# A change to a kernel

A Trainium2 kernel in Tile for eight cores. Each change is traced through the code before it is run; then its result is given, and at the end why.

## The inputs

From the reference program:

~~~python
kernel_name = 'mk_adaln_ffn_d1_seqx_r2_156cc9'
~~~

The reference program's inputs, by name, type and shape, before any split over the cores:

~~~text
x: bfloat16 [8, 512, 1024]
cond_1: bfloat16 [8, 1]
L0_cond_Wq: bfloat16 [1024, 1024]
L0_cond_Wk: bfloat16 [1024, 1024]
L0_cond_Wv: bfloat16 [1024, 1024]
L0_cond_Wo: bfloat16 [1024, 1024]
L0_ffn_weight: bfloat16 [1024, 1024]
L0_ffn_bias: bfloat16 [1024]
~~~

## The kernel

This version passes the check below.

~~~python
import concourse.bass as bass
from concourse import mybir
from concourse.libnrt import PhysicalAddress, get_dma_mask_from_physical
from concourse.masks import make_identity
from contextlib import ExitStack
BF = mybir.dt.bfloat16
F32 = mybir.dt.float32
I32 = mybir.dt.int32
ALU = mybir.AluOpType
ACTF = mybir.ActivationFunctionType
AX = mybir.AxisListType
ENG = mybir.EngineType
GROUPS = [list(range(8))]
CHIP = ("core_a", "core_b", "hbm")
MAGIC = 12582912.0
OFF = [0, 512, 1024, 896]
PIECES = [(0, 0, 1024), (1, 0, 1024), (2, 0, 512), (2, 512, 512), (3, 0, 512), (3, 512, 256), (3, 768, 256)]
L_LO, L_HI = 1e-10, 1e10
LOCAL = 3
def input_shard_spec():
    return {
        "x": (CHIP, None, None),
        "cond_1": (CHIP, None),
        "L0_cond_Wk": (CHIP, None),
        "L0_cond_Wv": (CHIP, None),
        "L0_cond_Wo": (CHIP, None),
        "L0_ffn_weight": (CHIP, None),
    }
def kernel(tc, ins, outs):
    nc = tc.nc
    out = outs[0]
    x_d = ins["x"]
    wq_d = ins["L0_cond_Wq"]
    with ExitStack() as es:
        def sb(name, bufs=1, **kw):
            return es.enter_context(tc.tile_pool(name=name, bufs=bufs, **kw))
        cst = sb("const")
        big = sb("big")
        pp = sb("pp")
        wts = sb("wts", 5)
        mid = sb("mid", 3)
        psg = es.enter_context(tc.tile_pool(name="psg", bufs=2, space=bass.MemoryType.PSUM))
        es.enter_context(tc.manual_schedule(engines={ENG.PE, ENG.DVE, ENG.Activation, ENG.Pool}))
        esA = ExitStack()
        early = esA.enter_context(tc.tile_pool(name="early", bufs=1))
        psA = ExitStack()
        psa = psA.enter_context(tc.tile_pool(name="psa", bufs=6, space=bass.MemoryType.PSUM))
        def gtile(name, shape=(128, 512), dt=F32):
            return psg.tile(list(shape), dt, name=name, tag="g")
        x_sb = big.tile([128, 4, 1024], BF, name="x_sb")
        SRC = {1: "L0_cond_Wk", 2: "L0_cond_Wv", 3: "L0_cond_Wo", 4: "L0_ffn_weight"}
        nat = [early.tile([128, 1024], BF, name=f"nat{i}") for i in range(5)]
        wqn = [early.tile([128, 1024], BF, name=f"wqn{j}") for j in range(LOCAL)]
        def load_shard(i, eng):
            eng.dma_start(nat[i][:], ins[SRC[i]][:, :])
        load_shard(1, nc.sync)
        nc.scalar.dma_start(x_sb[:, 0, :], x_d[0, 0:128, :])
        nc.sync.dma_start(x_sb[:, 1, :], x_d[0, 128:256, :])
        nc.scalar.dma_start(x_sb[:, 2, :], x_d[0, 256:384, :])
        nc.sync.dma_start(x_sb[:, 3, :], x_d[0, 384:512, :])
        nc.sync.dma_start(wqn[0][:], wq_d[0:128, :])
        nc.sync.dma_start(wqn[1][:], wq_d[128:256, :])
        pid = nc.sync.partition_id()
        nc.sync.dma_start(nat[0][:], wq_d[bass.ds(pid * 128, 128), :])
        nc.sync.dma_start(wqn[2][:], wq_d[256:384, :])
        cond_bc = cst.tile([128, 1], BF, name="cond_bc")
        bias_bc = cst.tile([128, 1024], BF, name="bias_bc")
        warm = cst.tile([128, 512], BF, name="warm")
        nc.vector.memset(warm[:], 0.0)
        ident = cst.tile([128, 128], BF, name="ident")
        make_identity(nc, ident[:])
        ones = cst.tile([128, 128], F32, name="ones")
        nc.vector.memset(ones[:], 1.0)
        scale = cst.tile([128, 1], F32, name="scale")
        magic = cst.tile([128, 1], F32, name="magic")
        nc.vector.memset(magic[:], MAGIC)
        v_sb = big.tile([128, 4, 16, 65], BF, name="v_sb")
        nc.gpsimd.memset(v_sb[:, :, :, 64:65], 1.0)
        nc.gpsimd.dma_start(cond_bc[:], ins["cond_1"][:, :].broadcast_to([128, 1]))
        cmask = cst.tile([128, 512], BF, name="cmask")
        nc.gpsimd.memset(cmask[:], 0.0)
        nc.gpsimd.affine_select(
            out=cmask[:, 384:512], in_=cmask[:, 384:512], pattern=[[-1, 128]], compare_op=ALU.is_ge, fill=-3e38,
            base=0, channel_multiplier=1,
        )
        junk = cst.tile([128, 1], F32, name="junk")
        nc.scalar.activation(junk[:], ones[:, 0:1], ACTF.Exp)
        pwm = gtile("pwm")
        for i in range(7):
            nc.tensor.matmul(pwm[:], lhsT=warm[:, 0:128], rhs=warm[:], start=True, stop=True)
        x_t = mid.tile([128, 8, 512], BF, name="x_t", tag="m")
        w_all = [wts.tile([128, 8, 1024], BF, name=f"w_all{i}", tag="w") for i in range(5)]
        w_t = [early.tile([128, 1024], BF, name=f"w_t{i}") for i in range(5)]
        wq_l = [early.tile([128, 1024], BF, name=f"wq_l{j}") for j in range(LOCAL)]
        def transpose8(dst, src, eng, pt):
            for d in range(8):
                nc.tensor.transpose(pt[:, d * 128:(d + 1) * 128], src[:, d * 128:(d + 1) * 128], ident[:])
            eng(dst, pt[:].rearrange("p (d f) -> p d f", d=8))
        def trA(dst, src, eng):
            transpose8(dst, src, eng, psa.tile([128, 1024], BF, name="ptA", tag="a"))
        def trG(dst, src, eng):
            transpose8(dst, src, eng, gtile("pt", (128, 1024), BF))
        def dve(dst, src):
            nc.vector.tensor_copy(dst, src)
        def act(dst, src):
            nc.scalar.copy(dst, src)
        def v8(ap):
            return ap.rearrange("p (d f) -> p d f", d=8)
        q_t = mid.tile([128, 8, 512], BF, name="q_t", tag="m")
        k_t = mid.tile([128, 8, 512], BF, name="k_t", tag="m")
        def proj_t(dst, w, j):
            pq = gtile("pq")
            for d in range(8):
                nc.tensor.matmul(pq[:], lhsT=w[:, d * 128:(d + 1) * 128], rhs=x_t[:, d, :], start=(d == 0), stop=(d == 7))
            nc.vector.tensor_copy(dst[:, j, :], pq[:])
        asum8 = cst.tile([1, 8], F32, name="asum8")
        alpha = cst.tile([128, 1], F32, name="alpha")
        asum = cst.tile([128, 1], F32, name="asum")
        asum1 = cst.tile([1, 1], F32, name="asum1")
        asum_tot = cst.tile([1, 1], F32, name="asum_tot")
        half = cst.tile([128, 2], F32, name="half")
        p_t = pp.tile([128, 8, 2, 1280], BF, name="p_t", offset=0)
        def K(j):
            proj_t(k_t, w_all[1][:, j, :], j)
        def Q(j):
            proj_t(q_t, wq_l[j] if j < LOCAL else w_all[0][:, j, :], j)
        with tc.collective(
            replica_groups=GROUPS, shared_outs=[*[w[:] for w in w_all], asum8[:]], sems=6,
        ) as cc:
            recv = cc.sems
            def w_send(i):
                inc = cc.remote_dma_broadcast_einops(
                    w_all[i][:], w_t[i][:], remote_sem=recv[i], repeat="R p f -> S p R f"
                )
                cc.wait_inc(recv[i], inc, acquire=[w_all[i][:]])
            trA(v8(w_t[1]), nat[1], act)
            w_send(1)
            for t in range(4):
                trA(x_t[:, :, t * 128:(t + 1) * 128], x_sb[:, t, :], act if t == 1 else dve)
            trA(v8(wq_l[0]), wqn[0], act)
            trA(v8(wq_l[1]), wqn[1], dve)
            nc.vector.tensor_scalar(scale[:], cond_bc[:], 4.0, 0.125, ALU.min, ALU.mult)
            Q(0)
            trA(v8(w_t[0]), nat[0], act)
            w_send(0)
            load_shard(4, nc.gpsimd)
            load_shard(2, nc.gpsimd)
            load_shard(3, nc.gpsimd)
            nc.gpsimd.dma_start(bias_bc[:], ins["L0_ffn_bias"][:].unsqueeze(0).broadcast_to([128, 1024]))
            trA(v8(wq_l[2]), wqn[2], act)
            Q(1)
            Q(2)
            nc.vector.tensor_reduce(asum[:], nat[4][:], AX.X, ALU.add, apply_absolute_value=True)
            K(0)
            K(1)
            ps_a = gtile("ps_a")
            nc.tensor.matmul(ps_a[0:1, 0:1], lhsT=asum[:], rhs=ones[:, 0:1], start=True, stop=True)
            nc.vector.tensor_copy(asum1[:], ps_a[0:1, 0:1])
            inc = cc.remote_dma_broadcast_einops(
                asum8[:], asum1[:], remote_sem=recv[5], repeat="R p f -> S p (R f)"
            )
            cc.wait_inc(recv[5], inc, acquire=[asum8[:]])
            psA.close()
            psS = ExitStack()
            pss = psS.enter_context(
                tc.tile_pool(name="pss", bufs=3, space=bass.MemoryType.PSUM, reuse_waits="tile")
            )
            def stile(name):
                return pss.tile([128, 2, 512], F32, name=name, tag="s")
            def scores(j):
                for blocks in ((0,), (1, 3), (2,)):
                    s = stile("s")
                    c = 0
                    for kb in blocks:
                        n = 512 - 128 * kb
                        for i in range(2):
                            nc.tensor.matmul(
                                s[:, i, c:c + n],
                                lhsT=k_t[64 * i:64 * i + 64, j, kb * 128:(kb + 1) * 128],
                                rhs=q_t[64 * i:64 * i + 64, j, kb * 128:512],
                                start=True, stop=True,
                            )
                        c += n
                    o = OFF[blocks[0]]
                    nc.scalar.activation(p_t[:, j, :, o:o + c], s[:, :, 0:c], ACTF.Exp, scale=scale[:])
                    for kb in blocks:
                        o = OFF[kb]
                        nc.gpsimd.affine_select(
                            out=p_t[:, j, :, o:o + 128], in_=p_t[:, j, :, o:o + 128],
                            pattern=[[0, 2], [1, 128]], compare_op=ALU.is_ge, fill=0.0, base=0, channel_multiplier=-1,
                        )
            scores(0)
            K(2)
            trG(v8(w_t[2]), nat[2], dve)
            w_send(2)
            scores(1)
            trG(v8(w_t[3]), nat[3], dve)
            w_send(3)
            for j in range(3, 8):
                Q(j)
                if j == 5:
                    nc.vector.tensor_reduce(asum_tot[:], asum8[:], AX.X, ALU.add)
                    ps_b = gtile("ps_b")
                    nc.tensor.matmul(ps_b[:, 0:1], lhsT=ones[0:1, :], rhs=asum_tot[:], start=True, stop=True)
                    nc.vector.tensor_scalar(alpha[:], ps_b[:, 0:1], 1.0 / (1024.0 * 1024.0), 1e-5, ALU.mult, ALU.max)
                    nc.vector.tensor_scalar(half[:, 0:1], alpha[:], 0.5, None, ALU.mult)
                    nc.vector.tensor_scalar(half[:, 1:2], alpha[:], -0.5, None, ALU.mult)
                    nc.vector.tensor_scalar(w_t[4][:], nat[4][:], half[:, 1:2], None, ALU.is_lt)
                    nc.vector.scalar_tensor_tensor(
                        nat[4][:], nat[4][:], half[:, 0:1], w_t[4][:], ALU.is_gt, ALU.subtract
                    )
                K(j)
                scores(j - 1)
                if j == 6:
                    trG(v8(w_t[4]), nat[4], dve)
                    w_send(4)
        esA.close()
        late = sb("late", reuse_waits="tile")
        a_nat = [late.tile([128, 16, 64], BF, name=f"a_nat{t}") for t in range(4)]
        l_all = cst.tile([128, 4, 16], F32, name="l_all")
        rl = cst.tile([128, 4, 16], F32, name="rl")
        def v_half(t, h):
            pv = gtile("pv")
            for d in range(8):
                nc.tensor.matmul(
                    pv[:], lhsT=x_t[:, d, t * 128:(t + 1) * 128],
                    rhs=w_all[2][:, 4 * h:4 * h + 4, d * 128:(d + 1) * 128], start=(d == 0), stop=(d == 7),
                )
            nc.vector.tensor_copy(
                v_sb[:, t, 8 * h:8 * h + 8, 0:64], pv[:].rearrange("p (h e) -> p h e", h=8)
            )
        def attend(t):
            for g in range(2):
                po = stile("po")
                pov = po[:, :, 0:260].rearrange("p b (h e) -> p b h e", h=4)
                for h8 in range(8):
                    h = 8 * g + h8
                    for kb in range(t + 1):
                        o = OFF[kb] + (t - kb) * 128
                        nc.tensor.matmul(
                            pov[:, h8 // 4, h8 % 4, :], lhsT=p_t[:, h // 2, h % 2, o:o + 128], rhs=v_sb[:, kb, h, :],
                            start=(kb == 0), stop=(kb == t),
                        )
                gs = slice(8 * g, 8 * g + 8)
                nc.vector.tensor_copy(l_all[:, t, gs].rearrange("p (b h) -> p b h", b=2), pov[:, :, :, 64])
                nc.vector.reciprocal(rl[:, t, gs], l_all[:, t, gs])
                nc.vector.tensor_tensor(
                    a_nat[t][:, gs, :].rearrange("p (b h) e -> p b h e", b=2), pov[:, :, :, 0:64],
                    rl[:, t, gs].rearrange("p (b h) -> p b h", b=2).unsqueeze(3).broadcast_to([128, 2, 4, 64]), ALU.mult,
                )
        v_half(0, 0)
        scores(7)
        for t in range(4):
            nc.gpsimd.tensor_tensor(x_sb[:, t, :], x_sb[:, t, :], bias_bc[:], ALU.add)
        v_half(0, 1)
        v_half(1, 0)
        v_half(1, 1)
        attend(0)
        v_half(2, 0)
        v_half(2, 1)
        attend(1)
        v_half(3, 0)
        v_half(3, 1)
        attend(3)
        a_t = mid.tile([128, 8, 512], BF, name="a_t", tag="m")
        def a_transpose(t, eng=act):
            trG(a_t[:, :, t * 128:(t + 1) * 128], a_nat[t][:].rearrange("p h e -> p (h e)"), eng)
        attend(2)
        a_transpose(0)
        a_transpose(1)
        a_transpose(3)
        good = cst.tile([128, 64], F32, name="good")
        cnt = cst.tile([128, 1], F32, name="cnt")
        lf = l_all[:].rearrange("p t h -> p (t h)")
        nc.vector.tensor_scalar(good[:], lf, L_HI, None, ALU.is_lt)
        nc.vector.scalar_tensor_tensor(good[:], lf, L_LO, good[:], ALU.is_gt, ALU.mult, accum_out=cnt[:])
        flag = cst.tile([1, 1], I32, name="flag")
        a_transpose(2)
        psS.close()
        pw = [[None] * 2 for _ in range(4)]
        psw = es.enter_context(tc.tile_pool(name="psw", bufs=1, space=bass.MemoryType.PSUM, reuse_waits="tile"))
        def wo_mm(t, h, e0=0, e1=8):
            if pw[t][h] is None:
                pw[t][h] = psw.tile([128, 512], F32, name="pw", tag="w", bufs=4)
            for e in range(e0, e1):
                nc.tensor.matmul(
                    pw[t][h][:], lhsT=a_t[:, e, t * 128:(t + 1) * 128],
                    rhs=w_all[3][:, 4 * h:4 * h + 4, e * 128:(e + 1) * 128], start=(e == 0), stop=(e == 7),
                )
        wo_mm(0, 0)
        ps_f = gtile("ps_f")
        nc.tensor.matmul(ps_f[0:1, 0:1], lhsT=cnt[:], rhs=ones[:, 0:1], start=True, stop=True)
        nc.vector.tensor_scalar(flag[:], ps_f[0:1, 0:1], 8191.5, None, ALU.is_lt)
        wo_mm(0, 1)
        unsafe = nc.values_load(flag[0:1, 0:1], min_val=0, max_val=1)
        with tc.If(unsafe != 0):
            with tc.For_i(0, 8, 1) as j:
                qs = late.tile([128, 512], BF, name="qs")
                ks = late.tile([128, 512], BF, name="ks")
                vs = late.tile([128, 4, 2, 65], BF, name="vs")
                nc.vector.tensor_copy(qs[:].unsqueeze(1), q_t[:, bass.ds(j, 1), :])
                nc.vector.tensor_copy(ks[:].unsqueeze(1), k_t[:, bass.ds(j, 1), :])
                nc.vector.tensor_copy(vs[:], v_sb[:, :, bass.ds(j * 2, 2), :])
                for i in range(2):
                    hs = slice(64 * i, 64 * i + 64)
                    for t in range(4):
                        n = 128 * (t + 1)
                        ps = psw.tile([128, 512], F32, name="ps", tag="f", bufs=2)
                        nc.tensor.matmul(
                            ps[:, 0:n], lhsT=qs[hs, t * 128:n], rhs=ks[hs, 0:n], start=True, stop=True
                        )
                        s2 = late.tile([128, 512], F32, name="s2")
                        nc.vector.scalar_tensor_tensor(
                            s2[:, 0:n], ps[:, 0:n], scale[:], cmask[:, 512 - n:512], ALU.mult, ALU.add
                        )
                        nm = late.tile([128, 1], F32, name="nm")
                        nc.vector.tensor_reduce(nm[:], s2[:, 0:n], AX.X, ALU.max)
                        nc.vector.tensor_scalar(nm[:], nm[:], -1.0, None, ALU.mult)
                        pe = late.tile([128, 512], BF, name="pe")
                        nc.scalar.activation(pe[:, 0:n], s2[:, 0:n], ACTF.Exp, bias=nm[:])
                        pt = gtile("pte", (128, 512), BF)
                        for kb in range(t + 1):
                            ksl = slice(kb * 128, (kb + 1) * 128)
                            nc.tensor.transpose(pt[:, ksl], pe[:, ksl], ident[:])
                        pes = late.tile([128, 512], BF, name="pes")
                        nc.vector.tensor_copy(pes[:, 0:n], pt[:, 0:n])
                        po = psw.tile([128, 65], F32, name="pof", tag="f", bufs=2)
                        for kb in range(t + 1):
                            nc.tensor.matmul(
                                po[:], lhsT=pes[:, kb * 128:(kb + 1) * 128], rhs=vs[:, kb, i, :],
                                start=(kb == 0), stop=(kb == t),
                            )
                        rf = late.tile([128, 1], F32, name="rf")
                        nc.vector.reciprocal(rf[:], po[:, 64:65])
                        nc.vector.tensor_scalar(
                            a_nat[t][:, bass.ds(j * 2 + i, 1), :], po[:, 0:64].unsqueeze(1), rf[:], None, ALU.mult
                        )
            for t in range(4):
                a_transpose(t, dve)
            wo_mm(0, 0)
            wo_mm(0, 1)
        os_w = wts.tile([128, 8, 1024], BF, name="os_w", tag="w")
        rcv = [
            wts.tile([128, 8, 1024], BF, name="rcv0", tag="w"),
            wts.tile([128, 8, 1024], BF, name="rcv1", tag="w"),
            pp.tile([128, 8, 1024], BF, name="rcv2", offset=0),
            pp.tile([128, 8, 1024], BF, name="rcv3", offset=16384),
        ]
        qx = [None] * 4
        sc = [None] * 4
        mx = [None] * 4
        qx_t = [None] * 4
        pf = [[None] * 2 for _ in range(4)]
        def wo_max(t, h):
            if h == 0:
                mx[t] = late.tile([128, 2], F32, name="mx", bufs=2)
            nc.vector.tensor_reduce(mx[t][:, h:h + 1], pw[t][h][:], AX.X, ALU.max, apply_absolute_value=True)
        def quant(t):
            s = late.tile([128, 4], F32, name="sc", bufs=4)
            sc[t] = s
            nc.vector.tensor_tensor(s[:, 3:4], mx[t][:, 0:1], mx[t][:, 1:2], ALU.max)
            nc.vector.tensor_scalar(s[:, 0:1], s[:, 3:4], 1e-5, 1.0 / 127.0, ALU.max, ALU.mult)
            nc.vector.reciprocal(s[:, 1:2], s[:, 0:1])
            qx[t] = [late.tile([128, 512], BF, name=f"qx{i}", bufs=2) for i in range(2)]
            r = [late.tile([128, 512], F32, name=f"r{i}", bufs=2) for i in range(2)]
            nc.scalar.activation(r[0][:], pw[t][0][:], ACTF.Identity, scale=s[:, 1:2], bias=magic[:])
            nc.vector.tensor_scalar(r[1][:], pw[t][1][:], s[:, 1:2], MAGIC, ALU.mult, ALU.add)
            for i in range(2):
                nc.vector.tensor_scalar(qx[t][i][:], r[i][:], MAGIC, -128.0, ALU.subtract, ALU.max)
            nc.vector.tensor_tensor(s[:, 2:3], s[:, 0:1], alpha[:], ALU.mult)
        def tq(t, h):
            if h == 0:
                qx_t[t] = [late.tile([128, 4, 128], BF, name=f"qx_t{i}", bufs=2) for i in range(2)]
            pt = gtile("ptq", (128, 4, 128), BF)
            for e in range(4):
                nc.tensor.transpose(pt[:, e, :], qx[t][h][:, e * 128:(e + 1) * 128], ident[:])
            nc.vector.tensor_scalar(qx_t[t][h][:], pt[:], 127.0, None, ALU.min)
        def ffn(t, h, e0=0, e1=8):
            if e0 == 0:
                pf[t][h] = psw.tile([128, 512], F32, name="pf", tag="f", bufs=2)
            for e in range(e0, e1):
                nc.tensor.matmul(
                    pf[t][h][:], lhsT=qx_t[t][e // 4][:, e % 4, :],
                    rhs=w_all[4][:, 4 * h:4 * h + 4, e * 128:(e + 1) * 128], start=(e == 0), stop=(e == 7),
                )
            if e1 == 8:
                nc.vector.scalar_tensor_tensor(
                    os_w[:, t, h * 512:(h + 1) * 512], pf[t][h][:], sc[t][:, 2:3], x_sb[:, t, h * 512:(h + 1) * 512],
                    ALU.mult, ALU.add,
                )
        wo_max(0, 0)
        wo_max(0, 1)
        quant(0)
        wo_mm(1, 0)
        wo_max(1, 0)
        wo_mm(1, 1, 0, 4)
        tq(0, 0)
        wo_mm(1, 1, 4, 6)
        tq(0, 1)
        wo_mm(1, 1, 6, 8)
        wo_max(1, 1)
        quant(1)
        ffn(0, 0)
        ffn(0, 1, 0, 4)
        tq(1, 0)
        ffn(0, 1, 4, 6)
        tq(1, 1)
        ffn(0, 1, 6, 8)
        wo_mm(2, 0)
        wo_max(2, 0)
        wo_mm(2, 1)
        wo_max(2, 1)
        quant(2)
        ffn(1, 0)
        ffn(1, 1, 0, 4)
        tq(2, 0)
        ffn(1, 1, 4, 6)
        tq(2, 1)
        ffn(1, 1, 6, 8)
        ffn(2, 0)
        wo_mm(3, 0)
        wo_max(3, 0)
        wo_mm(3, 1)
        wo_max(3, 1)
        quant(3)
        ffn(2, 1)
        tq(3, 0)
        tq(3, 1)
        ffn(3, 0)
        for q in range(2):
            pq4 = psw.tile([128, 256], F32, name="pfq", tag="f", bufs=2)
            for e in range(8):
                nc.tensor.matmul(
                    pq4[:], lhsT=qx_t[3][e // 4][:, e % 4, :], rhs=w_all[4][:, 4 + 2 * q:6 + 2 * q, e * 128:(e + 1) * 128],
                    start=(e == 0), stop=(e == 7),
                )
            c = slice(512 + 256 * q, 768 + 256 * q)
            nc.vector.scalar_tensor_tensor(
                os_w[:, 3, c], pq4[:], sc[3][:, 2:3], x_sb[:, 3, c], ALU.mult, ALU.add,
            )
        with tc.collective(replica_groups=GROUPS, shared_outs=[r[:] for r in rcv], sems=len(PIECES)) as cc:
            for arm in tc.SwitchCoreId([ENG.Pool, ENG.SP], n=128):
                rank = arm.logical % 8
                chip = [PhysicalAddress.from_phys(arm.pa.phys - arm.pa.pnc + c, node_id=arm.node_id_4) for c in range(8)]
                root = next(p for p in chip if p.to_logical() == arm.logical - rank)
                if rank == 0:
                    cc.wait_entry_barrier(synchronizes=[r[:] for r in rcv])
                    total = sum(
                        get_dma_mask_from_physical(p.phys, root.phys).bit_count() for p in chip if p.phys != root.phys
                    )
                    for i, (t, c, n) in enumerate(PIECES):
                        nc.sync.dma_start(out[0, t * 128:(t + 1) * 128, c:c + n], os_w[:, t, c:c + n])
                        cc.wait_inc(cc.sems[i], total, acquire=[rcv[t][:, :, c:c + n]])
                        nc.sync.dma_start(
                            out[1:8, t * 128:(t + 1) * 128, c:c + n].rearrange("b p f -> p b f"), rcv[t][:, 1:8, c:c + n]
                        )
                else:
                    for i, (t, c, n) in enumerate(PIECES):
                        cc.remote_dma(
                            rcv[t][:, rank, c:c + n], os_w[:, t, c:c + n], remote_sem=cc.sems[i],
                            pid=root.pnc, routing_id=root.rid,
                            dma_engine_mask=get_dma_mask_from_physical(arm.pa.phys, root.phys),
                        )
~~~

## The check

Each version is built for the chip and then run in the instruction-level simulator with its race detector on. The run must end, and the outputs must be finite and agree with the reference within bounds. A version can fail by a data race, a semaphore race, a deadlock, NaN or inf, wrong values, a read of memory that it has not written, or a refusal by the build. The simulator fills memory that was never written with NaN and refuses most reads of bytes that still belong to an earlier tile. Tile gives a tile its slot at its first write; tiles of one tag take their slots in the order in which the code first writes them, while other ready work may be reordered; a deadlock over slots is found when the kernel is built.

## Change 1, to the kernel above

~~~diff
--- before.py
+++ after.py
@@ -150,16 +150,8 @@
             trA(v8(wq_l[2]), wqn[2], act)
             Q(1)
             Q(2)
-            nc.vector.tensor_reduce(asum[:], nat[4][:], AX.X, ALU.add, apply_absolute_value=True)
             K(0)
             K(1)
-            ps_a = gtile("ps_a")
-            nc.tensor.matmul(ps_a[0:1, 0:1], lhsT=asum[:], rhs=ones[:, 0:1], start=True, stop=True)
-            nc.vector.tensor_copy(asum1[:], ps_a[0:1, 0:1])
-            inc = cc.remote_dma_broadcast_einops(
-                asum8[:], asum1[:], remote_sem=recv[5], repeat="R p f -> S p (R f)"
-            )
-            cc.wait_inc(recv[5], inc, acquire=[asum8[:]])
             psA.close()
             psS = ExitStack()
             pss = psS.enter_context(
@@ -191,14 +183,21 @@
                         )
             scores(0)
             K(2)
-            trG(v8(w_t[2]), nat[2], dve)
-            w_send(2)
             scores(1)
-            trG(v8(w_t[3]), nat[3], dve)
-            w_send(3)
             for j in range(3, 8):
                 Q(j)
-                if j == 5:
+                if j == 3:
+                    nc.vector.tensor_reduce(asum[:], nat[4][:], AX.X, ALU.add, apply_absolute_value=True)
+                    ps_a = gtile("ps_a")
+                    nc.tensor.matmul(ps_a[0:1, 0:1], lhsT=asum[:], rhs=ones[:, 0:1], start=True, stop=True)
+                    nc.vector.tensor_copy(asum1[:], ps_a[0:1, 0:1])
+                    inc = cc.remote_dma_broadcast_einops(
+                        asum8[:], asum1[:], remote_sem=recv[5], repeat="R p f -> S p (R f)"
+                    )
+                    cc.wait_inc(recv[5], inc, acquire=[asum8[:]])
+                    trG(v8(w_t[2]), nat[2], dve)
+                    w_send(2)
+                if j == 7:
                     nc.vector.tensor_reduce(asum_tot[:], asum8[:], AX.X, ALU.add)
                     ps_b = gtile("ps_b")
                     nc.tensor.matmul(ps_b[:, 0:1], lhsT=ones[0:1, :], rhs=asum_tot[:], start=True, stop=True)
@@ -211,7 +210,10 @@
                     )
                 K(j)
                 scores(j - 1)
-                if j == 6:
+                if j == 3:
+                    trG(v8(w_t[3]), nat[3], dve)
+                    w_send(3)
+                if j == 7:
                     trG(v8(w_t[4]), nat[4], dve)
                     w_send(4)
         esA.close()
@@ -259,23 +261,22 @@
         v_half(2, 0)
         v_half(2, 1)
         attend(1)
+        a_t = mid.tile([128, 8, 512], BF, name="a_t", tag="m")
+        def a_transpose(t, eng=act, pt=None):
+            pt = gtile("pt", (128, 1024), BF) if pt is None else pt
+            transpose8(a_t[:, :, t * 128:(t + 1) * 128], a_nat[t][:].rearrange("p h e -> p (h e)"), eng, pt)
         v_half(3, 0)
+        a_transpose(0, pt=pss.tile([128, 1024], BF, name="pta", tag="s"))
         v_half(3, 1)
         attend(3)
-        a_t = mid.tile([128, 8, 512], BF, name="a_t", tag="m")
-        def a_transpose(t, eng=act):
-            trG(a_t[:, :, t * 128:(t + 1) * 128], a_nat[t][:].rearrange("p h e -> p (h e)"), eng)
         attend(2)
-        a_transpose(0)
-        a_transpose(1)
-        a_transpose(3)
+        a_transpose(1, pt=pss.tile([128, 1024], BF, name="pta", tag="s"))
         good = cst.tile([128, 64], F32, name="good")
         cnt = cst.tile([128, 1], F32, name="cnt")
         lf = l_all[:].rearrange("p t h -> p (t h)")
         nc.vector.tensor_scalar(good[:], lf, L_HI, None, ALU.is_lt)
         nc.vector.scalar_tensor_tensor(good[:], lf, L_LO, good[:], ALU.is_gt, ALU.mult, accum_out=cnt[:])
         flag = cst.tile([1, 1], I32, name="flag")
-        a_transpose(2)
         psS.close()
         pw = [[None] * 2 for _ in range(4)]
         psw = es.enter_context(tc.tile_pool(name="psw", bufs=1, space=bass.MemoryType.PSUM, reuse_waits="tile"))
@@ -287,7 +288,10 @@
                     pw[t][h][:], lhsT=a_t[:, e, t * 128:(t + 1) * 128],
                     rhs=w_all[3][:, 4 * h:4 * h + 4, e * 128:(e + 1) * 128], start=(e == 0), stop=(e == 7),
                 )
+        pw[0][0] = gtile("pw0")
         wo_mm(0, 0)
+        a_transpose(3)
+        a_transpose(2)
         ps_f = gtile("ps_f")
         nc.tensor.matmul(ps_f[0:1, 0:1], lhsT=cnt[:], rhs=ones[:, 0:1], start=True, stop=True)
         nc.vector.tensor_scalar(flag[:], ps_f[0:1, 0:1], 8191.5, None, ALU.is_lt)
@@ -352,22 +356,32 @@
         qx_t = [None] * 4
         pf = [[None] * 2 for _ in range(4)]
         def wo_max(t, h):
+            if mx[t] is None:
+                mx[t] = late.tile([128, 4], F32, name="mx", bufs=2)
+                sc[t] = late.tile([128, 4], F32, name="sc", bufs=4)
+            m, s = mx[t], sc[t]
+            nc.vector.tensor_reduce(
+                m[:, h:h + 1], pw[t][h][:], AX.X, ALU.max, apply_absolute_value=True
+            )
             if h == 0:
-                mx[t] = late.tile([128, 2], F32, name="mx", bufs=2)
-            nc.vector.tensor_reduce(mx[t][:, h:h + 1], pw[t][h][:], AX.X, ALU.max, apply_absolute_value=True)
+                nc.vector.tensor_scalar(s[:, 0:1], m[:, 0:1], 1e-5, 1.0 / 127.0, ALU.max, ALU.mult)
+            else:
+                nc.vector.scalar_tensor_tensor(s[:, 0:1], m[:, h:h + 1], 1.0 / 127.0, s[:, 0:1], ALU.mult, ALU.max)
         def quant(t):
-            s = late.tile([128, 4], F32, name="sc", bufs=4)
-            sc[t] = s
-            nc.vector.tensor_tensor(s[:, 3:4], mx[t][:, 0:1], mx[t][:, 1:2], ALU.max)
-            nc.vector.tensor_scalar(s[:, 0:1], s[:, 3:4], 1e-5, 1.0 / 127.0, ALU.max, ALU.mult)
+            s = sc[t]
             nc.vector.reciprocal(s[:, 1:2], s[:, 0:1])
             qx[t] = [late.tile([128, 512], BF, name=f"qx{i}", bufs=2) for i in range(2)]
             r = [late.tile([128, 512], F32, name=f"r{i}", bufs=2) for i in range(2)]
             nc.scalar.activation(r[0][:], pw[t][0][:], ACTF.Identity, scale=s[:, 1:2], bias=magic[:])
-            nc.vector.tensor_scalar(r[1][:], pw[t][1][:], s[:, 1:2], MAGIC, ALU.mult, ALU.add)
+            if len(pw[t]) == 2:
+                nc.vector.tensor_scalar(r[1][:], pw[t][1][:], s[:, 1:2], MAGIC, ALU.mult, ALU.add)
+            else:
+                for q in range(2):
+                    nc.vector.tensor_scalar(
+                        r[1][:, q * 256:(q + 1) * 256], pw[t][1 + q][:], s[:, 1:2], MAGIC, ALU.mult, ALU.add
+                    )
             for i in range(2):
                 nc.vector.tensor_scalar(qx[t][i][:], r[i][:], MAGIC, -128.0, ALU.subtract, ALU.max)
-            nc.vector.tensor_tensor(s[:, 2:3], s[:, 0:1], alpha[:], ALU.mult)
         def tq(t, h):
             if h == 0:
                 qx_t[t] = [late.tile([128, 4, 128], BF, name=f"qx_t{i}", bufs=2) for i in range(2)]
@@ -375,7 +389,9 @@
             for e in range(4):
                 nc.tensor.transpose(pt[:, e, :], qx[t][h][:, e * 128:(e + 1) * 128], ident[:])
             nc.vector.tensor_scalar(qx_t[t][h][:], pt[:], 127.0, None, ALU.min)
-        def ffn(t, h, e0=0, e1=8):
+            if h == 1:
+                nc.vector.tensor_tensor(sc[t][:, 2:3], sc[t][:, 0:1], alpha[:], ALU.mult)
+        def ffn(t, h, e0=0, e1=8, evac=True):
             if e0 == 0:
                 pf[t][h] = psw.tile([128, 512], F32, name="pf", tag="f", bufs=2)
             for e in range(e0, e1):
@@ -383,11 +399,13 @@
                     pf[t][h][:], lhsT=qx_t[t][e // 4][:, e % 4, :],
                     rhs=w_all[4][:, 4 * h:4 * h + 4, e * 128:(e + 1) * 128], start=(e == 0), stop=(e == 7),
                 )
-            if e1 == 8:
-                nc.vector.scalar_tensor_tensor(
-                    os_w[:, t, h * 512:(h + 1) * 512], pf[t][h][:], sc[t][:, 2:3], x_sb[:, t, h * 512:(h + 1) * 512],
-                    ALU.mult, ALU.add,
-                )
+            if e1 == 8 and evac:
+                ffn_out(t, h)
+        def ffn_out(t, h):
+            nc.vector.scalar_tensor_tensor(
+                os_w[:, t, h * 512:(h + 1) * 512], pf[t][h][:], sc[t][:, 2:3], x_sb[:, t, h * 512:(h + 1) * 512],
+                ALU.mult, ALU.add,
+            )
         wo_max(0, 0)
         wo_max(0, 1)
         quant(0)
@@ -420,12 +438,21 @@
         ffn(2, 0)
         wo_mm(3, 0)
         wo_max(3, 0)
-        wo_mm(3, 1)
-        wo_max(3, 1)
+        pw[3] = [pw[3][0]]
+        for q in range(2):
+            p = psw.tile([128, 256], F32, name="pwq", tag="w", bufs=4)
+            pw[3].append(p)
+            for e in range(8):
+                nc.tensor.matmul(
+                    p[:], lhsT=a_t[:, e, 384:512], rhs=w_all[3][:, 4 + 2 * q:6 + 2 * q, e * 128:(e + 1) * 128],
+                    start=(e == 0), stop=(e == 7),
+                )
+            wo_max(3, 1 + q)
         quant(3)
-        ffn(2, 1)
+        ffn(2, 1, evac=False)
         tq(3, 0)
         tq(3, 1)
+        ffn_out(2, 1)
         ffn(3, 0)
         for q in range(2):
             pq4 = psw.tile([128, 256], F32, name="pfq", tag="f", bufs=2)
~~~

### Trace

1. The diff, hunk by hunk.
- Hunk 1 removes the `asum` reduction, `ps_a`, the `asum8` broadcast and its wait from before `psA.close()`.
- Hunk 2 puts that block at j==3 with the `w_t[2]` transpose and send. The `asum_tot`/`alpha`/quantization block moves from j==5 to j==7.
- Hunk 3 sends `w_t[3]` at the end of j==3 and `w_t[4]` at the end of j==7.
- Hunk 4 moves `a_t` (tag "m", bufs 3) earlier and runs `a_transpose(0)` between `v_half(3, 0)` and `v_half(3, 1)`. Transposes 0 and 1 use `pss` tiles, tag "s".
- Hunk 5 puts `pw[0][0]` in tag "g" (2 banks) and runs transposes 3 and 2 after `wo_mm(0, 0)`.
- Hunk 6 widens `mx` to 4 columns, allocates `sc` in `wo_max`, and folds the maximum into `s[:, 0:1]`.
- Hunks 7 and 8 move `s[:, 2:3]` into `tq` and split out `ffn_out`.
- Hunk 9 splits `wo_mm(3, 1)` into two 256-column tiles and delays `ffn_out(2, 1)`.

2. `asum`: is `nat[4]` still raw at j==3? Its load stays after `w_send(0)`. Its only overwrite is the `scalar_tensor_tensor` in the j==7 block, so the reduction reads raw weights. `asum8` is sent at j==3 and read at j==7. `alpha` and `half` are written before the two compares that use `half`, and `trG(v8(w_t[4]), nat[4], dve)` follows at the end of the same trip. Each step has its producer ahead of it.

3. Sends: the order was 1, 0, sum, 2, 3, 4. Now 1 and 0 are untouched, the sum and 2 are at the start of j==3, 3 at its end, and 4 at j==7. The order is unchanged and semaphores 0..5 keep one use each. Does a core need a remote tile before sending its own share? Before the sum, PE needs `w_all[1]` for K and `w_all[0]` for Q(3), both sent by every core earlier. `alpha` needs `asum8`, sent at j==3. `w_all[2]`, `[3]` and `[4]` are first read after the loop. No cross-core cycle closes.

4. Score loop: `scores(1)` uses K(1) and Q(1). At j=3, `scores(2)` uses K(2) and Q(2); j=5 runs scores(4); j=7 runs scores(6), and `scores(7)` comes after the loop. At j=3 tag "g" goes through pq, `ps_a`, pt, pq, pt, each evacuated by a DVE copy ahead of the next DVE step that depends on it. Two slots suffice.

5. `a_t`: tag "m" has three slots, held by `x_t`, `q_t` and `k_t`. The last two are read inside the later `tc.If`, so only `x_t` can give up its slot. Its last reads are the matmuls of `v_half(3, 1)`, yet the first write of `a_t`, the ACT copy of `a_transpose(0)`, now stands before them in code. Is that a cycle?
The ACT copy must wait for the PE matmuls. PE runs eight transposes into `pta`, which needs only a slot of tag "s" and `a_nat[0]`, already written by `attend(0)`. PE then runs `v_half(3, 1)`, which needs a "g" slot freed by a DVE copy of an earlier `pv`. DVE has no step there that waits for this ACT copy. So PE reaches the last read of `x_t`, the slot frees, and ACT proceeds. The cycle would need one total order over all engines. Slots are given at first write while other ready work goes on, and the engines have separate streams, as the Trainium skill's architecture page says. The internals of `manual_schedule` are not printed, so a residue of doubt remains here.

6. `pta` in "s": [128,1024] bf16 is 2048 bytes, one bank of a two-bank slot. Transposes write their input dtype, as the Trainium skill's PSUM page allows. While the first `pta` waits, `attend(3)` has two other slots of the three, and the ACT copy does not depend on `attend(3)`. The second `pta` follows `attend(2)`; `psw` then reuses these banks after their tiles are released.

7. `pw0` in "g": it lives from `wo_mm(0, 0)` until `quant(0)`, past the `If`. Remaining users in order are pt for t=3, pt for t=2, `ps_f`, and, in the branch, each `pte` and four more pt. If slots were given by strict rotation, the pt of t=2 would want the slot of `pw0` and hang, because its reader on ACT stands later. Slots come from a free pool, so pt of t=2 takes the slot that pt of t=3 frees through the ACT copy. `ps_f` frees by the DVE flag write, `pte` by the copy to `pes`. One free slot serves them all serially. In the branch `wo_mm(0, 0)` finds `pw[0][0]` not None and overwrites it with start=True. `ptq` may take either slot later.

8. Data of `a_t`: `wo_mm(0, 0)` reads columns 0:128, written by `a_transpose(0)`. t=1 is written before, t=3 and t=2 after it, all ahead of `wo_mm(1, 0)`. The branch rewrites all four with `a_transpose(t, dve)`, whose `pt=None` leads to a `gtile`. Nothing is read unwritten.

9. Scale: h==0 gives max(m0,1e-5)/127 in `s[:, 0:1]`; h≥1 gives max(m_h/127, s0). This equals the former value, since the scaling is monotonic. `sc` has four slots for four tiles. `mx[2]` reuses the slot of `mx[0]`, last read in `wo_max(0, 1)`. For t=3, h=0,1,2 fills columns 0..2 of 4.

10. Tag "w", 4 slots: (0,1), (1,0), (1,1), (2,0) fill them. (2,1) needs (0,1), freed by `quant(0)`; (3,0) and the first `pwq` need (1,0) and (1,1), freed by `quant(1)`; the second `pwq` needs (2,0), freed by `quant(2)`. All precede in code. `pw[3]` has length 3, so `quant(3)` reads `pw[3][1+q]` into `r[1]` columns 0:256 and 256:512. `w_all[3][:, 4 + 2 * q:6 + 2 * q, ...]` has 2×128=256 columns, matching the tile.

11. `sc[t][:, 2:3]` is written in `tq(t, 1)`. For t=0,1,2,3 that call stands before `ffn(t, 0)`, thus before every `ffn_out`. Tag "f": `pf(2,1)` is held while tq(3) runs; `ffn_out(2, 1)` is ahead of `ffn(3, 0)`, which uses the other slot, and the first `pfq` can take what `ffn_out(2, 1)` frees. DVE waits in tq(3) only for PE transposes, which do not need the "f" slot. All that the output pieces read of `os_w` is still written before they read it. Each added DVE op has at most one PSUM tensor input.

12. Weighing: the values agree and every read has its writer. The riskiest access is the first write of `a_t` ahead of the last `x_t` read; `v_half(3, 1)` runs on PE without waiting for that ACT copy, which closes it. Second is `pw0` holding one of two "g" slots, closed by the evacuation of each later "g" tile. The forecast is a pass, with a slot deadlock as the main alternative.

Verdict before the run: it passes the check (chance of passing: 75 in 100).

### Result

The version deadlocked.

~~~text
concourse.bass_interp.DeadlockException: Deadlock detected!
Tile pte_1054 (needed by I-1027, BassTileLoopBlock from kernel.py::301) is waiting for a slot of tag 'g' of pool 'psg' (bufs=2); only 1 of that tag's slots is held (by pw0_971), but this control-flow block can't start until as many are free as its body uses.
If the tiles on a line above must be live at the same time, raise bufs= for their tag or give some of them another tag.
Core 0 deadlocked waiting for tile slot pte_1054 (space=PSUM, bytes=262144, tag=Some("g_psg_110")) in instruction I-1027
Core 0, ins I-1214, InstMatmult from kernel.py::97 deadlocked waiting for instruction I-1146, InstTensorScalarPtr from kernel.py::339 to complete in instruction I-1214
Core 0, ins I-1214, InstMatmult from kernel.py::97 deadlocked waiting for instruction I-1062, InstTensorScalarPtr from kernel.py::339 to complete in instruction I-1214
Core 0, ins I-1214, InstMatmult from kernel.py::97 deadlocked waiting for instruction I-1027, BassTileLoopBlock from kernel.py::301 to start in instruction I-1214
Core 0, ins I-1214, InstMatmult from kernel.py::97 deadlocked waiting for instruction I-1199, InstMatmult from kernel.py::328 to start in instruction I-1214
Core 0, ins I-1215, InstMatmult from kernel.py::97 deadlocked waiting for instruction I-1214, InstMatmult from kernel.py::97 to start in instruction I-1215
Core 0, ins I-1215, InstMatmult from kernel.py::97 deadlocked waiting for instruction I-1199, InstMatmult from kernel.py::328 to start in instruction I-1215
Core 0
~~~

## Trying a fix

The message says that `pte_1054`, a tile of tag 'g' of pool 'psg' with bufs=2, keeps loop block I-1027 from starting: one slot is held by `pw0_971`, and the block needs as many free slots as its body uses. The body calls `gtile("pte", (128, 512), BF)` eight times, so it uses both. `pw[0][0] = gtile("pw0")` is written by `wo_mm(0, 0)` before the `If` and read by `quant(0)` after it, so 2 - 1 = 1 slot stays free. The I-1214 and I-1215 lines wait behind the block; the message is cut after them. Step 7 counted serial use instead of slots at entry. A repair can leave both slots free there. Dropping that line lets `wo_mm` take tag "w" of `psw`, unused by the branch's new tiles, and also covers the branch's `pt` tiles.

~~~diff
--- before.py
+++ after.py
@@ -289,5 +289,4 @@
                     rhs=w_all[3][:, 4 * h:4 * h + 4, e * 128:(e + 1) * 128], start=(e == 0), stop=(e == 7),
                 )
-        pw[0][0] = gtile("pw0")
         wo_mm(0, 0)
         a_transpose(3)
~~~

Before the `If`, every "g" tile but the warm-up's `pwm`, which nothing reads, is evacuated by ACT or DVE, so both slots free. Tag "w" now holds (0,0), (0,1), (1,0) and (1,1); (2,0) and (2,1) follow `quant(0)`, (3,0) and the first `pwq` follow `quant(1)`, and the second `pwq` follows `quant(2)`. All stand earlier in code. PSUM stays at 2 + 6 banks. The residual risk is a hidden fault in the one-bank `pta` tiles or the early `a_t`; it seems small. Chance of passing: 86 in 100.

The patched version passed the check.

The pass confirms that `pw0` in tag "g" was the fault and that the check met no second one behind it. The patched version was not run on a chip. The patch cures the fault and gives up one part of the change: the first Wo product again waits for banks of `pss`. Keeping `pw0` in "g" could be tried by moving `pte` to another tag, which no run tested.

## Why change 1 failed

The deciding rule is as the message puts it: this control-flow block, the `For_i`, can't start until as many slots of tag "g" are free as its body uses. Before the change, every "g" tile written ahead of the `If` had its last reader ahead of it too, and the first Wo product, which lives across the block, sat in tag "w", which the loop body does not use.

This failure arises in the build: no program comes out of it, and so a chip never meets it.

The trace in hindsight. Step 7 failed. It asked the right question about `pw0` across the `If`, then closed it with "One free slot serves them all serially." That assumed a loop body takes slots as straight-line code does. The printed `bufs=2`, the eight `pte` per trip and the late readers of `pw0` showed one slot held across a body that rotates through that tag. The exact demand of two is inferred: the message shows one slot held and calls the rest too few.

Step 12 repeated that closure, and ranked the `a_t` write in tag "m" as the riskiest access. The patched version leaves that order alone and passed, which supports step 5. It also keeps both `pta` tiles in tag "s", so step 6 holds in the check. For "g" users outside the block, step 7's remark that they can share one slot is not contradicted.

To carry over. When a tile is moved into a tag that a `tc.If` or `tc.For_i` body also uses, and it lives across that block, subtract it from `bufs` and check that the remaining slots cover what the body claims before it starts, not just one tile at a time.
